# A change to a kernel

A Trainium2 kernel in raw Bass. Each change is traced through the code before it is run; then its result is given, and at the end why.

## The kernel

This version passes the check below. Parts that the changes do not touch are left out, as marked.

~~~python
from contextlib import ExitStack
import numpy as np
import concourse.bass as bass
from concourse import mybir
ALU = mybir.AluOpType
ACT = mybir.ActivationFunctionType
F32 = mybir.dt.float32
AX_X = mybir.AxisListType.X
P = 128
EPS = 1e-5
GROUP = 4
ONE = 1
# ... lines 13 to 20 left out
class Chain:
    def __init__(self, eng, sem, before=0, length=None):
        self.eng, self.sem, self.before, self.length, self.n = eng, sem, before, length, 0
    def __call__(self, ins):
        self.n += 1
        ins.then_inc(self.sem, 1)
        self.eng.wait_ge(self.sem, self.before + self.n)
    def close(self):
        assert self.length == self.n, (self.length, self.n)
def decoder(nc, d, out):
    B, T, D = d["x"].shape
    NG = B // GROUP
    GT = GROUP * T
    KD = D // P
    NKV = d["ctx_768"].shape[1]
    DC = d["ctx_768"].shape[2]
    KB = 125
    NJ = NKV // KB
    C1 = DC - P
    XH, XD = 16, D // 16
# ... lines 41 to 43 left out
    AH, AD = 8, 64
    E = 8
# ... lines 46 to 50 left out
    with ctx:
        def sb(name, shape, dt=F32):
            return ctx.enter_context(nc.sbuf_tensor(name, shape, dt))
# ... lines 54 to 58 left out
        def count(name, start=ONE):
            counts.append((sem(name), start))
            return counts[-1][0]
        def start_counts():
            engines = (nc.gpsimd, nc.vector, nc.scalar, nc.tensor, nc.sync)
            for n, (s, start) in enumerate(counts):
# ... lines 65 to 72 left out
        bank = [psum[:, i, :] for i in range(8)]
# ... lines 74 to 79 left out
        cstat = sb("context_stat6", [KB, B * NJ, 6])
# ... lines 81 to 88 left out
        w.ln_gb = sb("w_ln_gb", [P, 2 * KD])
        w.ln_b_wide = sb("w_ln_b_wide", [P, KD, T])
        xa = []
        for n in range(2):
            a = Parts()
# ... lines 94 to 99 stand in the diff
            xa.append(a)
        xa[0].wo = sb("x0_wo", [P, KD, D])
        xa[0].bv = sb("x0_bv", [P, KD])
        xa[1].gb = sb("x1_gb", [P, 8])
        xa[1].b_wide = sb("x1_b_wide", [P, 4, P])
        for a in xa:
            a.wkh = sb(f"x{xa.index(a)}_wk_by_head", [P, 2, 2, P])
            a.wqh = sb(f"x{xa.index(a)}_wq_by_head", [P, KD, 2, P])
        cmv = sb("context_mean_var", [KB, B * NJ, 2])
        crstd = sb("context_rstd", [KB, B * NJ])
# ... lines 110 to 132 left out
        def rows(ap, parts):
# ... lines 134 to 140 left out
        setup_loads = [
            (w.o[:], d["L0_attn_W_out"].rearrange("(k p) n -> p k n", p=P)),
            (w.bv[:], cols(d["L0_attn_b_v"], 4)),
            (w.bo[:], rows(d["L0_attn_b_out"], T)),
            (w.ln_g[:], rows(d["L0_attn_ln_gamma"], T)),
            (w.ln_b[:], rows(d["L0_attn_ln_beta"], T)),
            (xa[0].wo[:], d["L0_xWo_T"].rearrange("(k p) n -> p k n", p=P)),
            (xa[0].bv[:], d["L0_xattn_bv"].rearrange("(k p) -> p k", p=P)),
            (xa[0].post[:], rows(d["L0_xattn_bo"], T)),
        ]
        later_loads = [
# ... lines 152 to 157 stand in the diff
            (w.out[:], d["L1_attn_W_out"].rearrange("(k p) n -> p k n", p=P)),
            (w.b_in_u[:], cols(d["L1_b_in_cols"], 9)),
            (w.b_in_v[:], rows(d["L1_attn_b_in"][512:1024], T)),
            (w.b_out[:], rows(d["L1_attn_b_out"], T)),
            (w.gq[:, 0:1], cols(d["L1_attn_gamma_q"], 1)),
            (w.gq[:, 1:2], cols(d["L1_attn_beta_q"], 1)),
            (w.gq[:, 2:3], cols(d["L1_attn_gamma_k"], 1)),
            (w.gq[:, 3:4], cols(d["L1_attn_beta_k"], 1)),
            (w.ln_gb[:, 0:KD], cols(d["L1_attn_ln_g"], KD)),
            (w.ln_gb[:, KD:2 * KD], cols(d["L1_attn_ln_b"], KD)),
# ... lines 168 to 173 stand in the diff
            (xa[1].gb[:, 0:KD], cols(d["L1_xattn_norm_g"], KD)),
# ... lines 175 to 180 stand in the diff
        head_biases = [(a, d[f"L{n}_xattn_b{q}"]) for n in range(2) for q, a in (("q", xa[n].bq), ("k", xa[n].bk))]
        turned_bias = nc.dram_tensor("biases_by_head", [len(head_biases), KD * P], F32, kind="Internal").ap()
        bias_turned = nc.alloc_semaphore(name="bias_turned")
        later_n = 16 * (len(later_loads) + len(head_biases))
        LATER = 3
# ... lines 186 to 196 left out
        def turn_biases(sp):
            for i, (_, src) in enumerate(head_biases):
# ... lines 199 to 202 left out
        def load_turned(sp):
            sp.wait_ge(bias_turned, 32 * len(head_biases))
            for i, (dst, _) in enumerate(head_biases):
# ... lines 206 to 209 left out
        with nc.Block() as block:
# ... lines 211 to 216 left out
            @block.gpsimd
            def _(pool):
                made = Chain(pool, const_ready)
                made(pool.memset(ident[:], 0.0))
                made(pool.affine_select(out=ident[:], in_=ident[:], compare_op=ALU.not_equal, fill=1.0,
# ... lines 222 to 228 stand in the diff
            for k in range(4):
                pe.matmul(banks[0][0:T, 0:D], wide(w.bv[:, k:k + 1], 1, T), w.o[:, k, :],
                          start=(k == 0), stop=(k == 3))
            for k in range(KD):
                last = pe.matmul(banks[1][0:T, 0:D], wide(xa[0].bv[:, k:k + 1], 1, T), xa[0].wo[:, k, :],
# ... lines 234 to 239 left out
        def fold_wide(pool, wide_ready):
# ... lines 241 to 244 left out
            for k in range(2):
                n = P if k == 0 else C1
                pool.tensor_scalar(xa[1].b_wide[0:n, 2 + k, :], ident[0:n, :], 0.0,
                                   xa[1].gb[0:n, 6 + k:7 + k], ALU.mult, ALU.add).then_inc(wide_ready, 1)
        def fold_pe(pe, wide_ready, folded_ps):
# ... lines 250 to 258 left out
            for m in range(KD):
                for k in range(KD):
                    pe.matmul(bank[0][:, 16 + m:17 + m], xa[1].wqh[:, k, m, :],
                              xa[1].gb[:, KD + k:KD + k + 1], start=(k == 0), stop=(k == KD - 1))
                for k in range(2):
                    n = P if k == 0 else C1
                    pe.matmul(bank[0][:, 32 + m:33 + m], xa[1].wkh[0:n, k, m, :],
                              xa[1].gb[0:n, 6 + k:7 + k], start=(k == 0), stop=(k == 1))
            for k in range(2):
                n = P if k == 0 else C1
# ... lines 269 to 275 stand in the diff
            fold(dve.tensor_tensor(w.b_in_u[:], w.b_in_u[:], bank[0][:, 0:9], ALU.add))
            fold(dve.scalar_tensor_tensor(out=xa[1].bq[:], in0=xa[1].bq[:], scalar=XD ** -0.5,
                                          in1=bank[0][:, 16:16 + KD], op0=ALU.mult, op1=ALU.add))
            fold(dve.tensor_tensor(xa[1].bk[:], xa[1].bk[:], bank[0][:, 32:32 + KD], ALU.add))
            fold(dve.tensor_tensor(xa[1].post[:], xa[1].post[:], bank[0][0:T, D:2 * D], ALU.add))
            for k in range(KD):
# ... lines 282 to 291 stand in the diff
            n, k, h, query = i // 8, i // 4 % 2, i // 2 % 2, i % 2
            if i == 0:
                act.wait_ge(later, later_n)
                act.activation(xa[0].bq[:], xa[0].bq[:], ACT.Copy, scale=XD ** -0.5)
            src, dst = (xa[n].wq, xa[n].wqh) if query else (xa[n].wk, xa[n].wkh)
            parts = src[:, k, :].rearrange("c (p h d) -> c h d p", h=2, d=XD)
            act.activation(dst[:, k, h, :].rearrange("c (d p) -> c d p", d=XD), parts[:, h], ACT.Copy,
                           scale=XD ** -0.5 if query else 1.0)
        def mean_var(dve, chain, six, stats, tmp, width):
            chain(dve.tensor_tensor(tmp[:, 0, :], six[:, :, 1], six[:, :, 4], ALU.add))
            chain(dve.tensor_tensor(tmp[:, 1, :], six[:, :, 1], six[:, :, 4], ALU.subtract))
# ... lines 303 to 331 left out
        env.nc, env.d, env.B, env.T, env.D, env.NG, env.GT, env.KD = (
            nc, d, B, T, D, NG, GT, KD)
        env.NKV, env.DC, env.KB, env.NJ, env.C1, env.XH, env.XD, env.AH = (
            NKV, DC, KB, NJ, C1, XH, XD, AH)
        env.AD, env.E, env.bank, env.x, env.mv, env.rstd, env.ident, env.norm_tmp = (
            AD, E, bank, x, mv, rstd, ident, norm_tmp)
        env.stat6, env.scratch, env.w, env.xa, env.sem, env.count, env.start_counts = (
            stat6, scratch, w, xa, sem, count, start_counts)
# ... lines 340 to 342 left out
        env.k_halves = nc.dram_tensor("k_halves", [B, 2, 2, P, NKV + 1], F32, kind="Internal").ap()
        env.v_rows = nc.dram_tensor("v_rows", [B, P, NJ * XH * (XD + 1)], F32, kind="Internal").ap()
# ... lines 345 to 349 left out
        env.cmv, env.crstd, env.VH = cmv, crstd, XD + 1
        env.fold_wide, env.fold_pe, env.fold_dve, env.FOLDS = fold_wide, fold_pe, fold_dve, FOLDS
# ... lines 352 to 367 left out
def self_attention(e):
    nc, sem, bank, x, mv, rstd, ident, w = e.nc, e.sem, e.bank, e.x, e.mv, e.rstd, e.ident, e.w
    T, D, B, NG, GT, KD, H, HD = e.T, e.D, e.B, e.NG, e.GT, e.KD, e.AH, e.AD
    UNITS = GROUP * 2
    HU = H // 2
    SCORE = (0, 6)
    TURNED, PV = bank[2], bank[3]
    psum, PAIR = e.psum, 2
    JOB = (bank[4], bank[5])
    Y = (0, 0, 1, 1)
# ... lines 378 to 386 left out
    R16 = e.KB // 16 * 16
    with ExitStack() as st:
        def sb(name, shape):
            return st.enter_context(nc.sbuf_tensor(name, shape, F32))
# ... lines 391 to 395 left out
        v = sb("sa_v", [T, 2, GROUP, H, HD])
# ... lines 397 to 401 left out
        crows = sb("sa_ctx_rows", [e.KB, CROWS, e.NJ, e.DC])
        count, flag = e.count, sem
# ... lines 404 to 410 left out
        q_ps, k_ps = count("sa_q_ps"), count("sa_k_ps")
# ... lines 412 to 424 left out
        def least(n):
            return max(n, 0) if type(n) is int else n
# ... lines 427 to 432 left out
        with nc.Block() as block:
            @block.sync
            def _(sp):
# ... lines 436 to 439 left out
                for b in range(B):
# ... lines 441 to 446 left out
                    sp.wait_ge(c_read, ONE + least(b - CROWS + 1))
                    rows_of = e.d["ctx_768"][b].rearrange("(j p) c -> p j c", p=e.KB)
                    for at in (slice(0, R16), slice(R16, e.KB)):
                        sp.dma_start(crows[at, b % CROWS], rows_of[at]).then_inc(c_loaded[b % CROWS], 16)
            @block.tensor
            def _(pe):
                def job(g, j, n):
                    r = g % 2
                    to = JOB[n % 2]
                    if j == "xT":
                        pe.wait_ge(xn_ready, ONE + g * GROUP + GROUP)
                        pe.wait_ge(v_act if n == 0 else v_dve, ONE + g * 2)
                        for s in range(GROUP):
                            last = pe.transpose(to[:, s * T:(s + 1) * T], xn[:, s, n * P:(n + 1) * P],
                                                ident[0:T, 0:T])
                        last.then_inc(xT_ps, 1)
                    if j in ("q", "k"):
                        wt, done, ready, to = (w.q, q_ps, q_ready, JOB[0]) if j == "q" else \
                                              (w.k, k_ps, k_ready, JOB[1])
                        if n == 0:
                            pe.wait_ge(xT_ready, ONE + g * KD + KD)
                        else:
                            pe.wait_ge(ready, ONE + g * 4 + n)
                        if j == "q" and n % 2 == 1:
                            pe.wait_ge(y_done, ONE + least((g - 1) * GROUP + n // 2 + 1))
                        for k in range(KD):
                            last = pe.matmul(to[:, 0:GT], wt[:, k, n * P:(n + 1) * P], xnT[:, r, k, :],
                                             start=(k == 0), stop=(k == KD - 1))
                        last.then_inc(done, 1)
                    if j == "v":
# ... lines 477 to 482 left out
                        if n % 2 == 1:
                            pe.wait_ge(y_done, ONE + least((g - 1) * GROUP + (3 if n == 1 else 4)))
                        for k in range(KD):
                            last = pe.matmul(to[0:T, :], xnT[:, r, k, n * T:(n + 1) * T], w.v[:, k, :],
                                             start=(k == 0), stop=(k == KD - 1))
                        last.then_inc(v_ps, 1)
                def scores(g, u):
# ... lines 490 to 494 left out
                    pe.wait_ge(shifted, ONE + least(g * UNITS + u - 1))
                    for i in range(PAIR):
                        for odd in range(2):
                            at = i * T
                            p0 = HD * odd
                            last = pe.matmul(bank[SCORE[part] + odd][0:T, at:at + T],
                                             qT[p0:p0 + HD, r, PAIR * part + i, s * T:(s + 1) * T],
                                             kT[p0:p0 + HD, r, PAIR * part + i, s * T:(s + 1) * T],
                                             start=True, stop=True)
                    last.then_inc(s_ps, 1)
                def turn_prob(g, u):
                    pe.wait_ge(weighed, ONE + g * UNITS + u + 1)
                    pe.wait_ge(pT_ready, ONE + g * UNITS + u)
                    for i in range(HU):
                        last = pe.transpose(TURNED[0:T, i * T:(i + 1) * T], prob[:, u % 2, i, :], ident[0:T, 0:T])
                    last.then_inc(pT_ps, 1)
                def values(g, u):
# ... lines 512 to 517 left out
                    for i in range(PAIR):
                        for odd in range(2):
                            last = pe.matmul(PV[odd * HD:(odd + 1) * HD, i * T:(i + 1) * T],
# ... lines 521 to 523 left out
                def project(g, s):
                    to = JOB[Y[s]]
                    if s == 3:
                        pe.wait_ge(v_dve, ONE + least(min(g + 1, NG - 1) * 2 + 1))
# ... lines 528 to 531 left out
                    for k in range(4):
                        last = pe.matmul(to[0:T, 0:D], oT[:, s % 2, k, :], w.o[:, k, :],
# ... lines 534 to 542 left out
                e.attention_biases_pe(pe, (TURNED, PV), fold_ps)
                pe.wait_ge(folded, 2)
                for n in range(NG * UNITS):
# ... lines 546 to 552 left out
                    values(g, u)
# ... lines 554 to 559 left out
            def _(act):
                e.make_rstd_act(act, std_ready, std_asked, e.norm_tmp[:, :, 0:X0])
                act.wait_ge(e.qk_loaded, e.qk_n)
                def job(g, j, n):
                    r = g % 2
                    if j == "xT":
                        act.wait_ge(xT_ps, ONE + g * KD + n + 1)
                        act.wait_ge(v_ps, ONE + least((g - 1) * GROUP))
                        act.activation(xnT[:, r, n, :], JOB[n][:, 0:GT], ACT.Copy).then_inc(xT_ready, 1)
                    if j == "q":
                        act.wait_ge(q_ps, ONE + g * 4 + n + 1)
                        act.wait_ge(s_ps, ONE + least(g * UNITS - UNITS))
                        act.activation(qT[:, r, n, :], JOB[0][:, 0:GT], ACT.Identity,
                                       bias=w.bq[:, n:n + 1]).then_inc(q_ready, 1)
                    if j == "k" and g == 0:
                        act.wait_ge(k_ps, ONE + n + 1)
                        act.activation(kT[:, 0, n, :], JOB[1][:, 0:GT], ACT.Identity,
                                       bias=w.bk[:, n:n + 1]).then_inc(k_ready, 1)
                    if j == "v" and n % 2 == 0:
                        act.wait_ge(v_ps, ONE + g * GROUP + n + 1)
                        act.wait_ge(pv_ps, ONE + least(g * UNITS - UNITS))
                        act.activation(v[:, r, n, :, 0:HD], JOB[0][0:T, :].rearrange("t (h e) -> t h e", e=HD),
                                       ACT.Copy).then_inc(v_act, 1)
                def exp(g, u):
                    act.wait_ge(shifted, ONE + g * UNITS + u + 1)
                    act.activation(prob[:, u % 2], prob[:, u % 2], ACT.Exp, scale=HD ** -0.5).then_inc(exp_done, 1)
                def copy_probT(g, u):
                    act.wait_ge(pT_ps, ONE + g * UNITS + u + 1)
                    act.wait_ge(pv_ps, ONE + least(g * UNITS + u - 1))
                    act.activation(probT[:, u % 2].rearrange("t a b -> t (a b)"), TURNED[0:T, 0:HU * T],
                                   ACT.Copy).then_inc(pT_ready, 1)
                def copy_oT(g, u):
                    s, part = divmod(u, 2)
                    act.wait_ge(pv_ps, ONE + g * UNITS + u + 1)
                    act.wait_ge(y_ps, ONE + least(g * GROUP + s - 1))
                    act.activation(oT[:, s % 2, PAIR * part:PAIR * (part + 1), :].rearrange("p a b -> p (a b)"),
                                   PV[:, 0:PAIR * T], ACT.Copy).then_inc(oT_ready, 1)
# ... lines 597 to 615 left out
            def _(dve):
# ... lines 617 to 621 left out
                def row_factors(chain, ready, asked, first, end):
                    e.make_rstd_dve(dve, chain, ready, asked, mv[:, first:end], rstd[:, first:end],
                                    e.norm_tmp[:, :, first:end], False, e.stat6[:, first:end])
# ... lines 625 to 627 left out
                def norm(g, s):
                    dve.wait_ge(xT_ps, ONE + g * KD)
                    b = g * GROUP + s
                    dve.tensor_scalar(xn[:, s, :], x[:, b, :], mv[:, b, 0:1], rstd[:, b:b + 1],
                                      ALU.subtract, ALU.mult).then_inc(xn_ready, 1)
                def job(g, j, n):
                    r = g % 2
                    if j == "k" and g > 0:
                        dve.wait_ge(k_ps, ONE + g * 4 + n + 1)
                        dve.wait_ge(s_ps, ONE + least(g * UNITS - UNITS))
                        dve.tensor_scalar(kT[:, r, n, :], JOB[1][:, 0:GT], w.bk[:, n:n + 1], None,
                                          ALU.add).then_inc(k_ready, 1)
                    if j == "v" and n % 2 == 1:
                        dve.wait_ge(v_ps, ONE + g * GROUP + n + 1)
                        dve.wait_ge(pv_ps, ONE + least(g * UNITS - UNITS))
                        dve.tensor_copy(v[:, r, n, :, 0:HD], JOB[1][0:T, :].rearrange("t (h e) -> t h e", e=HD))\
                           .then_inc(v_dve, 1)
                def shift(g, u):
# ... lines 646 to 651 left out
                    dve.wait_ge(pT_ps, ONE + least(g * UNITS + u - 1))
                    dve.tensor_tensor(prob[:, u % 2].rearrange("t (o i) k -> t o i k", o=2), sc,
                                      wide(m4.unsqueeze(3), 3, T), ALU.subtract).then_inc(shifted, 1)
# ... lines 655 to 669 left out
                def context_stats(g, s):
                    dve.wait_ge(c_loaded[s % CROWS], (g * (GROUP // CROWS) + s // CROWS) * 32 + 32)
                    dve.memset(e.scratch[:, s:s + 1], 0.0)
                    for j in range(e.NJ):
                        last = dve.bn_stats(e.cstat[:, (g * GROUP + s) * e.NJ + j, :], crows[:, s % CROWS, j, :])
# ... lines 675 to 687 left out
                e.attention_biases_dve(dve, (TURNED, PV), fold_ps, folded)
# ... lines 689 to 702 left out
                        job(*j)
                keep_y(NG - 1, GROUP - 1)
def context_writer(e, layer, first, n, tag, sb):
    nc, sem, bank, ident, d = e.nc, e.sem, e.bank, e.ident, e.d
    H, HD, KB, NJ, NKV, DC, C1, VH = e.XH, e.XD, e.KB, e.NJ, e.NKV, e.DC, e.C1, e.VH
# ... lines 708 to 714 stand in the diff
    CW = 2 * P
    F32R = mybir.dt.float32r
    ctxT = sb(tag + "ctxT", [P, TURNED, 2, NKV])
    halves = sb(tag + "halves", [P, 2, 2, 2, NKV + 1], F32R)
    v = sb(tag + "v", [P, 2, NJ, H, VH])
    if layer == 1:
        cnat = sb(tag + "cnat", [KB, LOADS, NJ, CW])
    preset = sem(tag + "preset")
    ctx_loaded = [sem(f"{tag}ctx_loaded{r}") for r in range(LOADS)]
# ... lines 724 to 742 stand in the diff
            for at in (slice(0, R16), slice(R16, KB)):
                sp.dma_start(cnat[at, r, :, 0:DC], rows_of[at]).then_inc(ctx_loaded[r], 16)
    def store(sp, i):
        b = first + i
# ... lines 747 to 757 stand in the diff
        for i in range(n):
            if layer == 1:
                while done < min(n, i + 2 + LOADS):
                    load(sp, done)
                    done += 1
            store(sp, i)
            if layer == 0 and i + LOADS < n:
# ... lines 765 to 771 stand in the diff
            sp.wait_ge(v_stored[r], 16 * ((n + 1 - r) // 2))
    def turn(pe, i):
        pe.wait_ge(cn_ready, ONE + i + 1)
        for k in range(2):
            pe.wait_ge(cT_ready, ONE + least(2 * i + k - 1))
            for j in range(NJ):
                last = pe.transpose(TURN[k][:, j * KB:(j + 1) * KB], cnat[:, i % LOADS, j, k * P:(k + 1) * P],
                                    ident[0:KB, 0:KB])
# ... lines 780 to 803 stand in the diff
                turn(pe, 0)
            if i + 1 < n:
                turn(pe, i + 1)
# ... lines 807 to 818 stand in the diff
            if i == 0:
                copy_cT(act, 0)
            if i + 1 < n:
                copy_cT(act, i + 1)
        if i == 0:
            act.wait_ge(preset, PRESETS)
        for m in range(2):
            act.wait_ge(k_ps, ONE + 2 * i + m + 1)
            if i >= 2:
# ... lines 828 to 845 stand in the diff
                              0.0, None, ALU.mult).then_inc(preset, 1)
    def norm(dve, i):
        r = i % LOADS
# ... lines 849 to 854 stand in the diff
    def vector(dve, i):
        if layer == 1:
            if i == 0:
                norm(dve, 0)
                norm(dve, 1)
            if i + 2 < n:
                norm(dve, i + 2)
        for m in range(2):
# ... lines 863 to 873 stand in the diff
def project_context(e):
    nc, sem, bank = e.nc, e.sem, e.bank
    B = e.B
    with ExitStack() as st:
        def sb(name, shape, dt=F32):
            return st.enter_context(nc.sbuf_tensor(name, shape, dt))
        c = context_writer(e, 0, 0, B, "p0_", sb)
        ctmp = sb("p0_ctmp", [e.KB, 3, B * e.NJ])
# ... lines 882 to 891 left out
        with nc.Block() as block:
# ... lines 893 to 924 left out
            def _(dve):
# ... lines 926 to 946 left out
                for i in range(B):
# ... lines 948 to 953 left out
                    if i == ASK:
                        chain = Chain(dve, c_chain)
                        e.make_rstd_dve(dve, chain, c_std, c_asked, e.cmv, e.crstd[:], ctmp, False, e.cstat, e.DC)
                        dve.wait_ge(folded_ps, 1)
                        e.fold_dve(dve, fold_chain)
def cross_attention(e, layer):
    nc, sem, psum, bank, x, mv, rstd, ident, d = e.nc, e.sem, e.psum, e.bank, e.x, e.mv, e.rstd, e.ident, e.d
    T, D, B, NG, KD, H, HD = e.T, e.D, e.B, e.NG, e.KD, e.XH, e.XD
    KB, NJ, NKV = e.KB, e.NJ, e.NKV
    HU, SU, HALF = e.XU, e.SU, e.HALF
    a = e.xa[layer]
    n_ = f"x{layer}_"
    ST = (bank[4], bank[5])
    PV, JOB = bank[6], bank[7]
    NU = GROUP * SU
    SS = SU * NJ
    VW, VH = P // HU, e.VH
    VROW = NJ * H * VH
# ... lines 972 to 978 left out
    with ExitStack() as st:
        def sb(name, shape, dt=F32):
            return st.enter_context(nc.sbuf_tensor(n_ + name, shape, dt))
        def count(name):
            return e.count(n_ + name)
# ... lines 984 to 990 left out
        kP = sb("kP", [P, 2, PAIRS, NKV + 1], F32R)
        v = sb("v", [P, 2, NJ * H * VH + VW - VH])
        mx = sb("neg_max", [T, RING, HU])
        diag = sb("diag", [T, RING, HU, T], F32R)
        ones = sb("ones", [T, KB], F32R)
        probT = sb("probT", [KB, 2, NJ, HU, T])
        o4T = sb("o4T", [P, 2, SU, T])
        rinv = sb("rinv", [T, H])
        o = sb("o", [T, H, HD])
# ... lines 1000 to 1002 left out
        zeroed, made = flag("zeroed"), flag("made")
# ... lines 1004 to 1015 left out
        def all_groups(eng, group):
            group(0, True, False)
            with eng.Fori(1, NG - 1) as g:
# ... lines 1019 to 1021 left out
        with nc.Block() as block:
            @block.sync
            def _(sp):
                def load_keys(g, s, half):
                    b = g * GROUP + s
                    r = s % 2
                    sp.wait_ge(st_ps, ONE + since(g, NU * NJ, SS * (s - 2) + (half + 1) * SS // 2))
                    parts = e.k_halves[bass.ds(b, 1)].rearrange("b h l (d p) n -> (b h) (l d) (p n)", d=HD)
                    pairs = slice(half * PAIRS // 2, (half + 1) * PAIRS // 2)
                    for h in range(2):
                        for again in range(2):
                            at = h * HALF + again * 2 * HD
                            sp.dma_start(kP[at:at + 2 * HD, r, pairs, :].rearrange("q p n -> q (p n)").bitcast(F32),
                                         parts[h, :, pairs.start * (NKV + 1):pairs.stop * (NKV + 1)])\
# ... lines 1036 to 1047 left out
                def load_query(g, s):
                    r = s % 2
                    sp.wait_ge(q_stored[r], g * (8 * GROUP) + 16 * (s // 2 + 1))
                    parts = e.q_halves[r].rearrange("h l (d p) t -> h l d (p t)", d=HD)
                    for h in range(2):
                        for l in range(2):
                            for again in range(2):
                                at = h * HALF + (2 * l + again) * HD
                                sp.dma_start(qP[at:at + HD, s, h].rearrange("q p t -> q (p t)").bitcast(F32),
                                             parts[h, l]).then_inc(q_loaded[s], 16)
                def group(g, is_first, last):
                    for s in range(GROUP):
                        if s < GROUP - 2 or not last:
                            to = (g + (s + 2) // GROUP, (s + 2) % GROUP)
                            store_query(*to)
                            load_keys(*to, 0)
                            load_query(*to)
                            load_keys(*to, 1)
                            load_values(*to)
# ... lines 1067 to 1081 left out
            def _(pe):
# ... lines 1083 to 1116 left out
                def exponent(g, i):
# ... lines 1118 to 1122 left out
                    pe.wait_ge(exp_done, ONE + since(g, NU * NJ, i - 1))
                    to = ST[i % 2][0:KB, 0:HU * T]
# ... lines 1125 to 1132 left out
                def values(g, u):
# ... lines 1134 to 1137 left out
                    pe.wait_ge(exp_done, ONE + g * (NU * NJ) + (u + 1) * NJ)
# ... lines 1139 to 1195 left out
                pe.wait_ge(made, 2)
# ... lines 1197 to 1201 left out
            def _(act):
                def clear(r):
                    act.activation(qP[:, r].rearrange("p h a t -> p (h a) t"), wide(ident[:, 0:T].unsqueeze(1), 1, H),
                                   ACT.Copy, scale=0.0).then_inc(zeroed, 1)
# ... lines 1206 to 1208 left out
                def copy_xT(g, s):
# ... lines 1210 to 1212 left out
                    act.activation(xnT[:].rearrange("p k t -> p (k t)"), JOB[:, 0:KD * T],
                                   ACT.Copy).then_inc(xT_ready, 1)
                def exp(g, i):
                    u, c = divmod(i, NJ)
                    act.wait_ge(st_ps, ONE + g * (NU * NJ) + i + 1)
# ... lines 1218 to 1220 left out
                def copy_o4(g, u):
# ... lines 1222 to 1224 left out
                    act.activation(o4T[:, s % 2, q, :], PV[:, 0:T], ACT.Copy).then_inc(o4_ready, 1)
                def copy_oT(g, s):
                    act.wait_ge(oT_ps, ONE + g * GROUP + s + 1)
                    act.wait_ge(y_ps, ONE + since(g, GROUP, s))
                    act.activation(oT[:].rearrange("p k t -> p (k t)"), JOB[:, 0:KD * T],
                                   ACT.Copy).then_inc(oT_ready, 1)
# ... lines 1231 to 1253 left out
            def _(pool):
                def make_diag(g, u):
                    pool.wait_ge(max_done, ONE + g * (2 * NU) + 2 * (u + 1))
                    pool.wait_ge(st_ps, ONE + since(g, NU * NJ, NJ * (u - RING + 1)))
# ... lines 1258 to 1276 left out
            def _(dve):
                dve.memset(v[:, :, VROW:], 0.0).then_inc(made, 1)
                chain = Chain(dve, pre)
                e.make_rstd_dve(dve, chain, std_ready, std_asked, mv, rstd[:], e.norm_tmp, layer == 1, e.stat6)
                dve.tensor_scalar(ones[:], ident[0:T, 0:KB], 0.0, 1.0, ALU.mult, ALU.add).then_inc(made, 1)
                def norm_x(g, s):
                    b = g * GROUP + s
                    dve.wait_ge(xT_ps, ONE + b)
                    dve.tensor_scalar(xn[:], x[:, b, :], mv[:, b, 0:1], rstd[:, bass.ds(b, 1)],
                                      ALU.subtract, ALU.mult).then_inc(xn_ready, 1)
                def split_q(g, s):
# ... lines 1288 to 1297 left out
                    dve.tensor_tensor(q_halves[:, r, :, 1], q_all[:], q_halves[:, r, :, 0], ALU.subtract).then_inc(q_cut, 1)
# ... lines 1299 to 1303 left out
                def normalise(g, s):
# ... lines 1305 to 1307 left out
                    dve.reciprocal(rinv[:], pv[:, :, HD]).then_inc(rinv_done, 1)
# ... lines 1309 to 1353 left out
def experts(e, layer):
    nc, sem, bank, x, mv, rstd, ident, d = e.nc, e.sem, e.bank, e.x, e.mv, e.rstd, e.ident, e.d
    T, D, B, NG, GT, KD, E = e.T, e.D, e.B, e.NG, e.GT, e.KD, e.E
# ... lines 1357 to 1369 left out
    with ExitStack() as st:
        def sb(name, shape, dt=F32):
            return st.enter_context(nc.sbuf_tensor(n_ + name, shape, dt))
        def count(name, start=ONE):
            return e.count(n_ + name, start)
# ... lines 1375 to 1410 left out
        with ExitStack() as inner:
# ... lines 1412 to 1416 left out
            gb = tmp("gate_b", [T, E])
# ... lines 1418 to 1426 left out
            top = tmp("top", [T, 6, B])
# ... lines 1428 to 1436 left out
            row = tmp("row", [T, 2 * B])
# ... lines 1438 to 1445 left out
            with nc.Block() as block:
                @block.sync
                def _(sp):
# ... lines 1449 to 1451 left out
                    if with_bias:
                        sp.dma_start(gb[:], d["L0_ffn_gate_b"].partition_broadcast(T)).then_inc(gate_loads, 16)
# ... lines 1454 to 1463 left out
                def _(pool):
                    made = Chain(pool, const_made)
# ... lines 1466 to 1520 left out
                def _(act):
# ... lines 1522 to 1530 left out
                    act.activation(top[:, 2, :], top[:, 2, :], ACT.Exp).then_inc(exp_done, 1)
                @block.vector
                def _(dve):
# ... lines 1534 to 1536 left out
                    def normed(g):
                        for s in range(GROUP):
                            b = g * GROUP + s
                            dve.tensor_scalar(xn[:, b, :], x[:, b, :], mv[:, b, 0:1], rstd[:, b:b + 1],
                                              ALU.subtract, ALU.mult).then_inc(xn_ready, 1)
# ... lines 1542 to 1603 left out
                    to, step = 0, 1
                    while step < E:
# ... lines 1606 to 1608 left out
                        to, step = 1 - to, 2 * step
# ... lines 1610 to 1688 left out
        with nc.Block() as block:
# ... lines 1690 to 1757 left out
            def _(act):
                def copy_xT(n, i, r):
                    act.wait_ge(turned, TWO + n + 1)
                    width = halves(n) * P
                    act.activation(xT[:, r, :, 0:width],
                                   bank[0][:, 0:KD * SLOTS].rearrange("p (k s) -> p k s", s=SLOTS)[:, :, 0:width],
                                   ACT.Copy).then_inc(xT_copied, 1)
# ... lines 1765 to 1805 left out
        with nc.Block() as block:
# ... lines 1807 to 1828 left out
            def _(pool):
                if layer == 0:
                    late.first_loaded(pool)
                for g in range(NG):
                    if g >= RING:
                        pool.wait_ge(added, 2 * GROUP * (g - RING + 1))
                    for c in range(2):
                        first = ONE + c * (B * T) + g * GT
# ... lines 1837 to 1854 left out
def gated_attention(e):
    nc, sem, bank, x, mv, rstd, ident, w = e.nc, e.sem, e.bank, e.x, e.mv, e.rstd, e.ident, e.w
    T, D, B, NG, GT, KD = e.T, e.D, e.B, e.NG, e.GT, e.KD
    EE = 512
    NE = EE // P
    with ExitStack() as st:
        def sb(name, shape):
            return st.enter_context(nc.sbuf_tensor("ga_" + name, shape, F32))
        def count(name):
            return e.count("ga_" + name)
# ... lines 1865 to 1885 left out
        def least(n):
            return max(n, 0)
        e.start_counts()
        with nc.Block() as block:
            @block.tensor
            def _(pe):
                def turn_in(g):
                    pe.wait_ge(xn_ready, ONE + g * GROUP + GROUP)
                    pe.wait_ge(y_read, ONE + least((g - 1) * GROUP))
# ... lines 1895 to 1899 left out
                def up(g, to, m, done):
# ... lines 1901 to 1903 left out
                    last.then_inc(done, 1)
                def base(g):
                    pe.wait_ge(xT_ready, ONE + g * KD + KD)
                    pe.wait_ge(y_read, ONE + least((g - 1) * GROUP))
                    up(g, bank[2], 2 * NE, z_ps)
                def gate(g, s):
                    pe.wait_ge(u_ready, ONE + least(g * NE + s - 1 if s >= 2 else g * NE))
                    pe.wait_ge(h_ready, ONE + g * NE)
                    up(g, bank[6 + s % 2], s, u_ps)
                def value(g, s):
                    pe.wait_ge(v_biased, ONE + least(g * GROUP + s - 1 if s >= 2 else g * GROUP))
# ... lines 1915 to 1936 left out
                def down(g, s, ms):
                    to = bank[s % 3]
# ... lines 1939 to 1977 left out
            def _(act):
                e.make_rstd_act(act, std1, asked1, e.norm_tmp)
                e.make_rstd_act(act, std2, asked2, e.norm_tmp)
                def copy_xT(g):
                    for k in range(KD):
                        act.wait_ge(xT_ps, ONE + g * KD + k + 1)
                        act.wait_ge(u_ps, ONE + least((g - 1) * NE))
                        act.wait_ge(v_ps, ONE + least((g - 1) * GROUP))
                        act.activation(xnT[:, g % 2, k, :], bank[k][:, 0:GT], ACT.Copy).then_inc(xT_ready, 1)
# ... lines 1987 to 2028 left out
            def _(dve):
# ... lines 2030 to 2032 left out
                def norm(g):
                    dve.wait_ge(xT_ps, ONE + g * KD)
                    for s in range(GROUP):
                        b = g * GROUP + s
                        dve.tensor_scalar(xn[:, s, :], x[:, b, :], mv[:, b, 0:1], rstd[:, b:b + 1],
                                          ALU.subtract, ALU.mult).then_inc(xn_ready, 1)
                def norm1(g, at):
                    if g > 0:
                        dve.wait_ge(tail, g * (2 * GROUP))
                    for s in at:
                        b = g * GROUP + s
                        dve.tensor_scalar(xn1[:, s, :], x[:, b, :], mv[:, b, 0:1], rstd1[:, b:b + 1],
                                          ALU.subtract, ALU.mult).then_inc(xn1_ready, 1)
# ... lines 2046 to 2119 left out
~~~

## The check

Each version is built for the chip and then run in the instruction-level simulator with its race detector on. The run must end, and the outputs must be finite and agree with the reference within bounds. A version can fail by a data race, a semaphore race, a deadlock, NaN or inf, wrong values, a read of memory that it has not written, or a refusal by the build. The simulator fills memory that was never written with NaN and refuses most reads of bytes that still belong to an earlier tile.

## Change 1, to the kernel above

~~~diff
--- before.py
+++ after.py
@@ -94,6 +94,7 @@
             a.wq = sb(f"x{n}_wq", [P, KD, D])
             a.wk = sb(f"x{n}_wk", [P, 2, D])
             a.wv = sb(f"x{n}_wv", [P, 2, D])
+            a.wv_twice = sb(f"x{n}_wv_twice", [P, D])
             a.bq = sb(f"x{n}_bq", [P, KD])
             a.bk = sb(f"x{n}_bk", [P, KD])
             a.post = sb(f"x{n}_post", [T, D])
@@ -152,6 +153,9 @@
             (xa[0].wq[:], d["L0_xWq_T"].rearrange("(k p) n -> p k n", p=P)),
             (xa[0].wk[:, 0, :], d["L0_xWk_T"][0:P, :]),
             (xa[0].wk[0:C1, 1, :], d["L0_xWk_T"][P:DC, :]),
+            (xa[0].wk[C1:P, 1, :], d["L0_xWk_T"][P:DC, :]),
+            (xa[0].wv_twice[0:C1, :], d["L0_xWv_T"][P:DC, :]),
+            (xa[0].wv_twice[C1:P, :], d["L0_xWv_T"][P:DC, :]),
             (xa[0].wv[:, 0, :], d["L0_xWv_T"][0:P, :]),
             (xa[0].wv[0:C1, 1, :], d["L0_xWv_T"][P:DC, :]),
             (w.in_[:], d["L1_attn_W_in"].rearrange("(k p) n -> p k n", p=P)),
@@ -168,6 +172,9 @@
             (xa[1].wq[:], d["L1_xattn_Wq"].rearrange("(k p) n -> p k n", p=P)),
             (xa[1].wk[:, 0, :], d["L1_xattn_Wk"][0:P, :]),
             (xa[1].wk[0:C1, 1, :], d["L1_xattn_Wk"][P:DC, :]),
+            (xa[1].wk[C1:P, 1, :], d["L1_xattn_Wk"][P:DC, :]),
+            (xa[1].wv_twice[0:C1, :], d["L1_xattn_Wv"][P:DC, :]),
+            (xa[1].wv_twice[C1:P, :], d["L1_xattn_Wv"][P:DC, :]),
             (xa[1].wv[:, 0, :], d["L1_xattn_Wv"][0:P, :]),
             (xa[1].wv[0:C1, 1, :], d["L1_xattn_Wv"][P:DC, :]),
             (xa[1].post[:], rows(d["L1_xattn_bv"], T)),
@@ -175,6 +182,7 @@
             (xa[1].gb[:, KD:2 * KD], cols(d["L1_xattn_norm_b"], KD)),
             (xa[1].gb[:, 4:5], cols(d["L1_xattn_tnorm_g"][0:P], 1)),
             (xa[1].gb[0:C1, 5:6], d["L1_xattn_tnorm_g"][P:DC].rearrange("(p a) -> p a", a=1)),
+            (xa[1].gb[C1:P, 5:6], d["L1_xattn_tnorm_g"][P:DC].rearrange("(p a) -> p a", a=1)),
             (xa[1].gb[:, 6:7], cols(d["L1_xattn_tnorm_b"][0:P], 1)),
             (xa[1].gb[0:C1, 7:8], d["L1_xattn_tnorm_b"][P:DC].rearrange("(p a) -> p a", a=1)),
         ]
@@ -222,7 +230,6 @@
                                         base=0, pattern=[[-1, P]], channel_multiplier=1))
                 for n in range(2):
                     wt = xa[n]
-                    made(pool.memset(wt.wk[C1:P, 1, :], 0.0))
                     made(pool.memset(wt.wv[C1:P, 1, :], 0.0))
         def attention_biases_pe(pe, banks, fold_ps):
             pe.wait_ge(loads, 16 * len(setup_loads))
@@ -269,7 +276,7 @@
                 last = pe.matmul(bank[0][0:T, D:2 * D], xa[1].b_wide[0:n, 2 + k, 0:T], xa[1].wv[0:n, k, :],
                                  start=(k == 0), stop=(k == 1))
             last.then_inc(folded_ps, 1)
-        FOLDS = 5 + 4 * KD
+        FOLDS = 6 + 4 * KD
         def fold_dve(dve, fold_chain):
             fold = Chain(dve, fold_chain, 0, FOLDS)
             fold(dve.tensor_tensor(w.b_in_v[:], w.b_in_v[:], bank[1][0:T, :], ALU.add))
@@ -282,10 +289,11 @@
                 fold(dve.tensor_scalar(w.in_[:, k, :], w.in_[:, k, :], w.ln_gb[:, k:k + 1], None, ALU.mult))
                 n = P if k == 0 else C1
                 wqh, wkh, wv = (xa[1].wqh[:, k].rearrange("c h n -> c (h n)"),
-                                xa[1].wkh[0:n, k].rearrange("c h n -> c (h n)"), xa[1].wv[0:n, k, :])
+                                xa[1].wkh[:, k].rearrange("c h n -> c (h n)"), xa[1].wv[0:n, k, :])
                 fold(dve.tensor_scalar(wqh, wqh, xa[1].gb[:, k:k + 1], None, ALU.mult))
-                for wt in (wkh, wv):
-                    fold(dve.tensor_scalar(wt, wt, xa[1].gb[0:n, 4 + k:5 + k], None, ALU.mult))
+                fold(dve.tensor_scalar(wkh, wkh, xa[1].gb[:, 4 + k:5 + k], None, ALU.mult))
+                fold(dve.tensor_scalar(wv, wv, xa[1].gb[0:n, 4 + k:5 + k], None, ALU.mult))
+            fold(dve.tensor_scalar(xa[1].wv_twice[:], xa[1].wv_twice[:], xa[1].gb[:, 5:6], None, ALU.mult))
             fold.close()
         BY_HEAD = 2 * 2 * KD * 2
         def weight_by_head(act, i):
@@ -708,7 +716,8 @@
     D = e.D
     a = e.xa[layer]
     TURN, KEYS = (bank[0], bank[1]), (bank[2], bank[3])
-    V01, V2 = (bank[4], bank[5]), (bank[6], bank[7])
+    V02, V1 = (bank[4], bank[5]), (bank[6], bank[7])
+    SHARES = 3 if layer == 0 else 2
     LOADS = 4 if layer == 0 else 3
     TURNED = 4 if layer == 0 else 2
     R16 = KB // 16 * 16
@@ -724,19 +733,19 @@
     k_stored, v_stored = [sem(tag + "k_even"), sem(tag + "k_odd")], [sem(tag + "v_even"), sem(tag + "v_odd")]
     cn_ready, cT_ps, cT_ready = e.count(tag + "cn_ready"), e.count(tag + "cT_ps"), e.count(tag + "cT_ready")
     k_ps, k_high, k_low = e.count(tag + "k_ps"), e.count(tag + "k_high"), e.count(tag + "k_low")
-    v01_ps, v2_ps = e.count(tag + "v01_ps"), e.count(tag + "v2_ps")
-    v01_ready, v2_ready = e.count(tag + "v01_ready"), e.count(tag + "v2_ready")
-    PRESETS = 5
+    v02_ps, v1_ps = e.count(tag + "v02_ps"), e.count(tag + "v1_ps")
+    v02_ready, v1_ready = e.count(tag + "v02_ready"), e.count(tag + "v1_ready")
+    PRESETS = 4
     c = Parts()
     def least(m):
         return max(m, 0)
     def load(sp, i):
         r, b = i % LOADS, first + i
         if layer == 0:
-            sp.wait_ge(v2_ps, ONE + least(i - LOADS + 1))
-            for k in range(2):
-                m = P if k == 0 else C1
-                sp.dma_start(ctxT[0:m, r, k, :], d["ctx_T"][k * P:k * P + m, b, :]).then_inc(ctx_loaded[r], 16)
+            sp.wait_ge(v02_ps, ONE + least(i - LOADS + 1))
+            sp.dma_start(ctxT[:, r, 0, :], d["ctx_T"][0:P, b, :]).then_inc(ctx_loaded[r], 16)
+            for at in (slice(0, C1), slice(C1, P)):
+                sp.dma_start(ctxT[at, r, 1, :], d["ctx_T"][P:DC, b, :]).then_inc(ctx_loaded[r], 16)
         else:
             sp.wait_ge(cT_ps, ONE + least(2 * (i - LOADS + 1)))
             rows_of = d["ctx_768"][b].rearrange("(j p) c -> p j c", p=KB)
@@ -747,11 +756,10 @@
         sp.wait_ge(k_low, ONE + 2 * i + 2)
         sp.dma_start(e.k_halves[b].rearrange("h l p n -> p (h l) n"),
                      halves[:, i % 2].rearrange("p h l n -> p (h l) n").bitcast(F32)).then_inc(k_stored[i % 2], 16)
-        sp.wait_ge(v01_ready, ONE + i + 1)
-        sp.wait_ge(v2_ready, ONE + i + 1)
+        sp.wait_ge(v02_ready, ONE + i + 1)
+        sp.wait_ge(v1_ready, ONE + i + 1)
         sp.dma_start(e.v_rows[b], v[:, i % 2].rearrange("p c h e -> p (c h e)")).then_inc(v_stored[i % 2], 16)
     def sync(sp):
-        sp.wait_ge(preset, 1)
         for i in range(min(n, LOADS)):
             load(sp, i)
         done = LOADS
@@ -765,7 +773,7 @@
                 load(sp, i + LOADS)
     def first_loaded(eng):
         for r in range(LOADS):
-            eng.wait_ge(ctx_loaded[r], 32)
+            eng.wait_ge(ctx_loaded[r], 16 * SHARES)
     def stored(sp):
         for r in range(2):
             sp.wait_ge(k_stored[r], 16 * ((n + 1 - r) // 2))
@@ -780,24 +788,26 @@
             last.then_inc(cT_ps, 1)
     def project(pe, i):
         if layer == 0:
-            pe.wait_ge(ctx_loaded[i % LOADS], 32 * (i // LOADS) + 32)
+            pe.wait_ge(ctx_loaded[i % LOADS], 16 * SHARES * (i // LOADS + 1))
         else:
             pe.wait_ge(cT_ready, ONE + 2 * i + 2)
+        low, top = slice(0, C1), slice(C1, P)
+        cT = ctxT[:, i % TURNED]
+        values = (V02[i % 2][0:KB, 0:D], V1[i % 2][0:KB, 0:D], V02[i % 2][0:KB, D:2 * D])
+        pe.wait_ge(v02_ready, ONE + least(i - 1))
+        pe.wait_ge(v1_ready, ONE + least(i - 1))
+        for j, rows in enumerate((low, top)):
+            pe.matmul(values[j], cT[rows, 1, j * KB:(j + 1) * KB], a.wv_twice[rows, :], start=True, stop=False)
+        pe.wait_ge(k_low, ONE + 2 * i)
+        for m, rows in enumerate((low, top)):
+            pe.matmul(KEYS[m][:, 0:NKV], a.wkh[rows, 1, m, :], cT[rows, 1, :], start=True, stop=False)
         for m in range(2):
-            pe.wait_ge(k_low, ONE + least(2 * i + m - 1))
-            for k in range(2):
-                last = pe.matmul(KEYS[m][:, 0:NKV], a.wkh[:, k, m, :], ctxT[:, i % TURNED, k, :],
-                                 start=(k == 0), stop=(k == 1))
-            last.then_inc(k_ps, 1)
-        for js, to, done, ready in ((range(2), V01[i % 2], v01_ps, v01_ready),
-                                    (range(2, NJ), V2[i % 2], v2_ps, v2_ready)):
-            pe.wait_ge(ready, ONE + least(i - 1))
-            for j in js:
-                at = j % 2 * D
-                for k in range(2):
-                    last = pe.matmul(to[0:KB, at:at + D], ctxT[:, i % TURNED, k, j * KB:(j + 1) * KB],
-                                     a.wv[:, k, :], start=(k == 0), stop=(k == 1))
-            last.then_inc(done, 1)
+            pe.matmul(KEYS[m][:, 0:NKV], a.wkh[:, 0, m, :], cT[:, 0, :], start=False, stop=True).then_inc(k_ps, 1)
+        pe.matmul(values[1], cT[:, 0, KB:2 * KB], a.wv[:, 0, :], start=False, stop=True).then_inc(v1_ps, 1)
+        pe.matmul(values[0], cT[:, 0, 0:KB], a.wv[:, 0, :], start=False, stop=True)
+        for k in range(2):
+            last = pe.matmul(values[2], cT[:, k, 2 * KB:3 * KB], a.wv[:, k, :], start=(k == 0), stop=(k == 1))
+        last.then_inc(v02_ps, 1)
     def tensor(pe, i):
         if layer == 1:
             if i == 0:
@@ -807,12 +817,12 @@
         project(pe, i)
     def all_read(pe):
         pe.wait_ge(k_low, ONE + 2 * n)
-        pe.wait_ge(v01_ready, ONE + n)
-        pe.wait_ge(v2_ready, ONE + n)
+        pe.wait_ge(v02_ready, ONE + n)
+        pe.wait_ge(v1_ready, ONE + n)
     def copy_cT(act, i):
         for k in range(2):
             act.wait_ge(cT_ps, ONE + 2 * i + k + 1)
-            act.wait_ge(v2_ps, ONE + least(i - 1))
+            act.wait_ge(v02_ps, ONE + least(i - 1))
             act.activation(ctxT[:, i % TURNED, k, :], TURN[k][:, 0:NKV], ACT.Copy).then_inc(cT_ready, 1)
     def scalar(act, i):
         if layer == 1:
@@ -828,18 +838,15 @@
                 act.wait_ge(k_stored[i % 2], 16 * (i // 2))
             act.activation(halves[:, i % 2, m, 0, 0:NKV], KEYS[m][:, 0:NKV], ACT.Identity,
                            bias=a.bk[:, m:m + 1]).then_inc(k_high, 1)
-        act.wait_ge(v01_ps, ONE + i + 1)
+        act.wait_ge(v02_ps, ONE + i + 1)
         if i >= 2:
             act.wait_ge(v_stored[i % 2], 16 * (i // 2))
-        act.activation(v[0:KB, i % 2, 0:2, :, 0:HD], V01[i % 2][0:KB, :].rearrange("p (c h e) -> p c h e", c=2, e=HD),
-                       ACT.Copy).then_inc(v01_ready, 1)
+        act.activation(v[0:KB, i % 2, 0:NJ:2, :, 0:HD],
+                       V02[i % 2][0:KB, :].rearrange("p (c h e) -> p c h e", c=2, e=HD),
+                       ACT.Copy).then_inc(v02_ready, 1)
     def presets(dve):
-        if layer == 0:
-            dve.memset(ctxT[C1:P, :, 1, :], 0.0).then_inc(preset, 1)
-        else:
-            dve.memset(cnat[:, :, :, DC:CW], 0.0).then_inc(preset, 1)
         dve.memset(v[:], 0.0).then_inc(preset, 1)
-        dve.wait_ge(preset, 2)
+        dve.wait_ge(preset, 1)
         dve.memset(v[:, :, :, :, HD:VH], 1.0).then_inc(preset, 1)
         for r in range(2):
             dve.tensor_scalar(halves[:, r, :, :, NKV], ident[:, 0:4].rearrange("p (m l) -> p m l", l=2),
@@ -849,6 +856,8 @@
         dve.wait_ge(ctx_loaded[r], 32 * (i // LOADS) + 32)
         for j in range(NJ):
             row = (first + i) * NJ + j
+            dve.tensor_scalar(cnat[:, r, j, DC:CW], cnat[:, r, j, P:DC], e.cmv[:, row, 0:1],
+                              e.crstd[:, row:row + 1], ALU.subtract, ALU.mult)
             last = dve.tensor_scalar(cnat[:, r, j, 0:DC], cnat[:, r, j, 0:DC], e.cmv[:, row, 0:1],
                                      e.crstd[:, row:row + 1], ALU.subtract, ALU.mult)
         last.then_inc(cn_ready, 1)
@@ -863,11 +872,11 @@
             dve.wait_ge(k_high, ONE + 2 * i + m + 1)
             dve.scalar_tensor_tensor(halves[:, i % 2, m, 1, 0:NKV], KEYS[m][:, 0:NKV], a.bk[:, m:m + 1],
                                      halves[:, i % 2, m, 0, 0:NKV], ALU.add, ALU.subtract).then_inc(k_low, 1)
-        dve.wait_ge(v2_ps, ONE + i + 1)
+        dve.wait_ge(v1_ps, ONE + i + 1)
         if i >= 2:
             dve.wait_ge(v_stored[i % 2], 16 * (i // 2))
-        dve.tensor_copy(v[0:KB, i % 2, 2, :, 0:HD], V2[i % 2][0:KB, 0:D].rearrange("p (h e) -> p h e", e=HD))\
-           .then_inc(v2_ready, 1)
+        dve.tensor_copy(v[0:KB, i % 2, 1, :, 0:HD], V1[i % 2][0:KB, 0:D].rearrange("p (h e) -> p h e", e=HD))\
+           .then_inc(v1_ready, 1)
     c.sync, c.stored, c.tensor, c.all_read = sync, stored, tensor, all_read
     c.scalar, c.presets, c.vector, c.first_loaded = scalar, presets, vector, first_loaded
     return c
~~~

### Trace

1. Hunks, in order.
- `a.wv_twice` is a new [P, D] tile per layer.
- `later_loads` gains copies of the second weight block on partitions C1:P of `wk`, both halves of `wv_twice`, and `gb[C1:P, 5:6]`.
- The pool memset of `wk[C1:P, 1]` goes; the `wv` one stays.
- `FOLDS` becomes 6 + 4·KD. `wkh` is folded on all partitions, and `wv_twice` is folded.
- Banks: `V02` = 4, 5 and `V1` = 6, 7. `SHARES` is 3 or 2, and `PRESETS` is 4.
- `load` issues three DMAs in layer 0. `sync` loses its wait on `preset`.
- `project` is reordered with half-row matmuls. Copies to `v` now split as c = 0, 2 (ACT) and c = 1 (DVE).
- `norm` writes the pad of `cnat`, and the pad memsets go.

2. Shapes. `V02[i % 2][0:KB, :]` split as c=2 × H × 16 fits a 512-column bank with D = 256, so KD = 2. Are the copied halves of equal size? `[C1:P]` receives `[P:DC]`, so 128 − C1 = C1, giving C1 = 64 and DC = 192. The 512-wide bank agrees with D = 256; the exact DC is in the unseen inputs. `CW` = 256, so the pad DC:CW has 64 columns, as does P:DC if DC = 192. NJ = 3 follows from `V2` having held the single block j = 2. NKV = 375.

3. Space. The growth is 2 tiles × 1024 B = 2 KiB per partition. The total cannot be formed from the printed lines.

4. Who writes `wk[C1:P, 1]` before `weight_by_head` reads `src[:, k, :]` on all partitions? The new DMA does. ACT runs `act.wait_ge(later, later_n)` first, and `later_n` is computed from `len(later_loads)`, so it grows along. The issuing lines are left out, among them any use of `LATER = 3`. The pool chain on `const_ready` shrinks by two steps, but its wait values come from `self.n`. No other printed line waits on `const_ready`.

5. Fold count. Five up front (`b_in_v`, `b_in_u`, `bq`, `bk`, `post`), then per k `in_`, `wqh`, `wkh`, `wv` = 4 × 2 = 8, then `wv_twice` = 1. The total is 14, and `FOLDS` = 6 + 8 = 14, so the assert in `close` holds. `wkh[:, 1]` is scaled by `gb[:, 5:6]`, whose upper half is now loaded. Could DVE touch `wv_twice` before its DMA lands? DVE waits for `folded_ps`. PE increments it after reading `wkh`, which ACT wrote after `later_n`. That chain covers every later load. `fold_pe` reads only `wkh[0:n]` and `wv[0:n]`, before DVE scales them.

6. Layer 0 loads. Each `load` adds 3 × 16 = 48. `project(0)` waits for 48·1; `project(4)`, on slot 0 again, for 96. `first_loaded` waits for `16 * SHARES`, which is 32 in layer 1, where it is called. Can `load(4)` overwrite slot 0 early? It waits for `v02_ps >= 1 + 1`, the increment on the last matmul of `project(0)`. The Trainium skill's TensorE page says matmuls complete in program order, so all reads of the slot are over. Both halves of block 1 are DMA-written, so the removed memset and the `preset` wait guarded bytes now written by the DMAs themselves.

7. Row tiles. `values[0]` uses rows 0:64 into bank 4 or 5; `values[1]` uses rows 64:128 into bank 6 or 7. `KEYS[0]` takes rows 0:64 into bank 2 and `KEYS[1]` rows 64:128 into bank 3. The Trainium skill's PSUM page reports a collision when different row tiles write one bank × quadrant together. Here each pair has separate banks. The full-height matmul that follows into bank 2 occupies every row group, including those of the earlier half. Operand starts match: `cT[rows, 1]` with `wv_twice[rows]`, and `wkh[rows, 1]` with `cT[rows, 1]`, at 0 or 64. Self attention's scores already use fp32 operands at partition 64.

8. Accumulation bits. `values[0]` opens bank 4 with `start=True`, then adds with `start=False`. Only afterwards does `values[2]` use `start=True` at columns 256:512 of the same bank. That clears bits, not data, and `values[0]` receives nothing more. `values[2]` for k = 1 multiplies duplicated rows 64:128 by `wv[C1:P, 1]`, still memset to zero, so the duplicate adds nothing. `values[0]` and `values[1]` count block 1 once. KEYS does too: half rows, then `wkh[:, 0]`. The sums are right in both layers.

9. Bank reuse. `project(i)` waits for `v02_ready` and `v1_ready >= 1 + (i − 1)`: at i = 2 this is 2, the copies of item 0, which used the same bank pair. At i = 0 and 1 the value is 1, the start value. For KEYS, `k_low >= 1 + 2i` means both reads of item i − 1 are done; each `k_low` follows `k_high`, so ACT's read is done too.

10. Deadlock? `project(i)` needs `k_low` of item i − 1. DVE gives that in its m loop, before its `v1_ps` wait, after ACT's `k_high`, which needs `k_ps` of item i − 1. The V waits need `scalar(i−2)` and `vector(i−2)`, which need `v02_ps` and `v1_ps` of item i − 2 and stores of item i − 4. Layer 1's `load(i + 4)` before `store(i)` needs `turn(i + 1)`, which PE issues before `project(i)`. No cycle appears. The values in `all_read`, 1 + 2n and 1 + n, are reached exactly.

11. Copies to `v`. ACT writes `0:NJ:2`, c = 0 and 2, matching bank columns 0:256 (j = 0) and 256:512 (j = 2). DVE writes c = 1 from `V1`. `store` waits for both flags. ACT and DVE read different banks.

12. Presets. `v` memset 1, ones 1, halves 2, a sum of 4 = `PRESETS`. `wait_ge(preset, 1)` follows the sole increment so far, so the memset has landed before the ones are written.

13. Layer 1 `norm`. Every slot's pad is written before `turn` reads it, so no unwritten bytes remain. After the transpose, partitions 64:128 of `ctxT[.., 1]` repeat 0:64. Is the source P:DC still raw at that read? The pad op stands before the in-place op for the same j. That leaves a write-after-read pair on DVE without a wait. The Trainium skill calls the Vector queue strict FIFO and describes a start-to-start gap in which the next op waits for the pipe to empty; its stale case is read-after-write, which this is not. Can norm(3) overwrite slot 0's pad while `turn(0)` reads? It waits for `ctx_loaded[0]` at 64; `load(3)` waited for `cT_ps >= 1 + 2`, both transposes of item 0. `cn_ready` sits on the last op of the FIFO.

14. Weighing. No printed line gives a fault. The riskiest new access is the pad read of `cnat[:, r, j, P:DC]` next to the in-place write, closed by its place ahead of that write in the DVE queue. Second is `values[2]` clearing bank 4 or 5, closed by `values[0]` finishing first. Residual risk lies in the SBUF total and the unseen load issue. The forecast is a pass.

Verdict before the run: it passes the check (chance of passing: 83 in 100).

### Result

The version failed with a data race.

~~~text
RaceCondition: Single-core race (core 0)
WRITE(f0_d_cnat) without proper synchronization with prior op READ(f0_d_cnat) which is DVE instruction #1695, but this WRITE is only synchronized with DVE instructions through #1691.
Prior Instruction I-13854 : DVE TensorScalarPtr wait:S[d_ctx_loaded0]>=32 out=[dt.float32@f0_d_cnat_set+192:[[2304, 125], [1, 64]]] in=[dt.float32@f0_d_cnat_set+128:[[2304, 125], [1, 64]], dt.float32@context_mean_var_set:[[192, 125], [1, 1]], dt.float32@context_rstd_set:[[96, 125], [1, 1]]] op0=AluOpType.subtract reverse0=False op1=AluOpType.mult reverse1=False apply_transpose=False is_tensor_scalar_addr=False is_scalar_tensor_tensor=False is_tensor_tensor_scan=False negate_second_output=False 
Current Instruction I-13855 : DVE TensorScalarPtr out=[dt.float32@f0_d_cnat_set:[[2304, 125], [1, 192]]] in=[dt.float32@f0_d_cnat_set:[[2304, 125], [1, 192]], dt.float32@context_mean_var_set:[[192, 125], [1, 1]], dt.float32@context_rstd_set:[[96, 125], [1, 1]]] op0=AluOpType.subtract reverse0=False op1=AluOpType.mult reverse1=False apply_transpose=False is_tensor_scalar_addr=False is_scalar_tensor_tensor=False is_tensor_tensor_scan=False negate_second_output=False 
~~~

## Trying a fix

The message names two DVE TensorScalarPtr instructions of `norm(0)`, for slot 0 and j = 0. The prior one, I-13854, is DVE instruction #1695: it reads 64 columns of `f0_d_cnat` at offset 128, `P:DC`, and writes them at 192, `DC:CW`. The current one, I-13855, rewrites columns 0 to 191 in place and is synchronized only through #1691, so nothing orders its write behind #1695's read. The added `DC:CW` line set this off. Step 13 saw the pair but closed it by queue order, which the detector does not accept. With both instructions kept, the repair must supply a completion wait or an explicit drain between each pad read and the in-place write of the same `j`. Running all NJ pad instructions first lets one increment and one wait per item cover j = 0 to 2 and every slot, with the loads unchanged.

~~~diff
--- before.py
+++ after.py
@@ -730,4 +730,5 @@
         cnat = sb(tag + "cnat", [KB, LOADS, NJ, CW])
     preset = sem(tag + "preset")
+    pad_done = sem(tag + "pad_done")
     ctx_loaded = [sem(f"{tag}ctx_loaded{r}") for r in range(LOADS)]
     k_stored, v_stored = [sem(tag + "k_even"), sem(tag + "k_odd")], [sem(tag + "v_even"), sem(tag + "v_odd")]
@@ -857,6 +858,10 @@
         for j in range(NJ):
             row = (first + i) * NJ + j
-            dve.tensor_scalar(cnat[:, r, j, DC:CW], cnat[:, r, j, P:DC], e.cmv[:, row, 0:1],
-                              e.crstd[:, row:row + 1], ALU.subtract, ALU.mult)
+            pad = dve.tensor_scalar(cnat[:, r, j, DC:CW], cnat[:, r, j, P:DC], e.cmv[:, row, 0:1],
+                                    e.crstd[:, row:row + 1], ALU.subtract, ALU.mult)
+        pad.then_inc(pad_done, 1)
+        dve.wait_ge(pad_done, i + 1)
+        for j in range(NJ):
+            row = (first + i) * NJ + j
             last = dve.tensor_scalar(cnat[:, r, j, 0:DC], cnat[:, r, j, 0:DC], e.cmv[:, row, 0:1],
                                      e.crstd[:, row:row + 1], ALU.subtract, ALU.mult)
~~~

`norm` runs once per item in ascending order, so `pad_done` reaches i + 1 exactly when the last pad instruction of item i completes. All three raw reads then precede the in-place writes. DVE waits only on its own earlier instruction, so no cycle arises. The new risks are one more semaphore per writer in an unprinted total, and a later fault that the first one hid in layer 1. The layer 0 phase likely ran clean before the message, which favours a pass. Chance of passing: 87 in 100.

The patched version passed the check.

The run confirms that waiting on `pad_done` before the in-place loop cures the race, and that the added semaphore fits and no later failure shows; the patched version was not run on a chip. The pad copies stay. One wait covers three blocks, so the in-place write for `j` = 0 also waits for the pads of `j` = 1 and 2, which it does not need. The forecast's "layer 0 phase likely ran clean" rested partly on left-out lines.

## Why change 1 failed

The deciding rule comes from the message: for the race detector, program order on the Vector engine alone does not order a write after an overlapping read. Before the change no such pair stood in `norm`, since each in-place instruction touched only its own `j`.

Harm on a chip is unclear. The Trainium skill's VectorE page says a next op that is not held starts earlier, and both instructions start in quadrant 0; its measured stale data is read after write and does not settle this case.

The trace in hindsight. Step 13 found the pair, "a write-after-read pair on DVE without a wait", and then closed it on strict FIFO and on the gap in which the pipe empties. That let issue order and the gap stand for completion. The page it drew on calls the gap a start-to-start gap, not a data-visibility fence. "Its stale case is read-after-write, which this is not" closed the step on the absence of a rule.

The printed code showed the needed discipline: `Chain` waits after every instruction on its own engine, and `presets` has `dve.wait_ge(preset, 1)` between two overlapping `v` memsets, which step 12 itself noted.

Step 14 repeats the error as "closed by its place ahead of that write in the DVE queue". The counts in steps 5, 6, 9 and 12 hold.

To carry over. When an instruction is added that reads bytes a later instruction on the same Vector queue overwrites, look for a wait between the two that covers the read's completion, directly or through another engine. Under this checker, queue order on the Vector engine does not close a write after read.
